# A change to a kernel

A Trainium2 kernel in raw Bass. Each change is traced through the code before it is run; then its result is given, and at the end why.

## The inputs

The reference program's inputs, by name, type and shape:

~~~text
x: float32 [8, 128, 128]
ctx_768: float32 [8, 77, 96]
g_xattn: float32 [2]
g_ffn: float32 [2]
L0_xattn_Wq: float32 [128, 1024]
L0_xattn_Wk: float32 [96, 1024]
L0_xattn_Wv: float32 [96, 1024]
L0_xattn_Wout: float32 [1024, 128]
L0_xattn_bout: float32 [128]
L0_ffn_Wr: float32 [128, 8]
L0_ffn_W1: float32 [8, 128, 512]
L0_ffn_W3: float32 [8, 128, 512]
L0_ffn_W2: float32 [8, 512, 128]
L1_xattn_Wq: float32 [128, 1024]
L1_xattn_Wk: float32 [96, 1024]
L1_xattn_Wv: float32 [96, 1024]
L1_xattn_Wo: float32 [1024, 128]
L1_xattn_bo: float32 [128]
L1_ffn_w_router: float32 [128, 8]
L1_ffn_w_gating: float32 [128, 8]
L1_ffn_w_gate: float32 [8, 128, 512]
L1_ffn_w_up: float32 [8, 128, 512]
L1_ffn_w_down: float32 [8, 512, 128]
~~~

## The kernel

This version passes the check below. Parts that the changes do not touch are left out, as marked.

~~~python
from contextlib import ExitStack
import numpy as np
import concourse.bass as bass
from concourse import mybir
F32 = mybir.dt.float32
F32R = mybir.dt.float32r
BF16 = mybir.dt.bfloat16
U32 = mybir.dt.uint32
ALU = mybir.AluOpType
ACT = mybir.ActivationFunctionType
AX = mybir.AxisListType
P = 128
D = 128
C = 96
B, S, M = 8, 128, 77
T = B * S
TT = T // P
# ... lines 18 to 21 left out
H1, DH1 = 16, 64
E, F = 8, 512
FT = F // P
TOPK = 2
CAP = max(1, -(-T * TOPK * 5 // (4 * E)))
# ... lines 27 to 59 left out
def keep_busy(pe, g, bank, n):
    for _ in range(n):
        pe.matmul(g.psum[:, bank, :], g.warm[:, 0:P], g.warm[:], start=True, stop=True)
# ... lines 63 to 95 left out
def prepare0(core, g, io):
    nc = core.nc
    with ExitStack() as stack:
# ... lines 99 to 118 left out
        pe_done, hi_done, lo_done = c.sem("a_pe"), c.sem("a_hi"), c.sem("a_lo")
# ... lines 120 to 165 left out
        def _(act):
# ... lines 167 to 171 left out
            for j in range(JOBS):
# ... lines 173 to 177 left out
                act.activation(to.hi, ps, ACT.Copy, scale=factor).then_inc(hi_done, 1)
            act.wait_ge(loaded["small"], 64)
            act.activation(g.gates[:], gates_raw[:], ACT.Tanh).then_inc(hi_done, 1)
# ... lines 181 to 196 left out
        def _(dve):
            step = Chain(dve, g.dve_steps)
            dve.memset(warm[:], 0.0).then_inc(warm_done, 1)
            for j in range(JOBS):
# ... lines 201 to 208 left out
                dve.wait_ge(hi_done, j + 1)
# ... lines 210 to 265 left out
PAIR = 2
def tiles_of(p):
    return slice(p * PAIR, (p + 1) * PAIR)
def route_stats(dve, own, g, t):
    own(dve.bn_stats(g.stats[:, t, :], g.x[:, t, :]))
def route_moments(dve, own, g, p):
    own.need()
    for t in range(p * PAIR, (p + 1) * PAIR):
# ... lines 274 to 284 left out
def route_normalise(eng, g, t):
    r = g.route
    eng.wait_ge(r.rstd_done, t // PAIR + 1)
    eng.tensor_scalar(r.xn[:, t, :], g.x[:, t, :], g.moments[:, t, 0:1], r.rstd[:, t:t + 1],
                      ALU.subtract, ALU.mult).then_inc(r.xn_done, 1)
def route_turn(pe, g, p):
    r = g.route
    pe.wait_ge(r.xn_done, PAIR * (p + 1))
    for i in range(PAIR):
        last = pe.transpose(r.turned_ps[:, i * P:(i + 1) * P], r.xn[:, p * PAIR + i, :], g.ident[:])
# ... lines 295 to 299 left out
def route_logits(pe, g, p):
# ... lines 301 to 303 left out
    for i in range(PAIR):
# ... lines 305 to 310 left out
def route_top(dve, own, g, p):
    r = g.route
    dve.wait_ge(r.clipped, p + 1)
    for t in range(p * PAIR, (p + 1) * PAIR):
        last = dve.max(r.top[:, t, :], r.logits[:, t, :])
    own(last)
def route_index(dve, own, g, p):
    r = g.route
    own.need()
    for t in range(p * PAIR, (p + 1) * PAIR):
        last = dve.max_index(r.index[:, t, :], r.top[:, t, :], r.logits[:, t, :])
    last.then_inc(r.best_done, 1)
def route_expert(eng, g, p):
    r = g.route
    eng.wait_ge(r.best_done, p + 1)
    eng.tensor_copy(r.expert[:, tiles_of(p), :], r.index[:, tiles_of(p), 0:TOPK]).then_inc(r.expert_done, 1)
def route_choose(dve, g, p):
# ... lines 328 to 330 left out
    for k in range(TOPK):
        last = dve.tensor_tensor(r.chosen[:, k, at, :], r.lane[:],
                                 r.expert[:, at, k:k + 1].to_broadcast([P, PAIR, E]), ALU.is_equal)
# ... lines 334 to 340 left out
def route_seen(eng, own, g, p):
# ... lines 342 to 345 left out
    own(eng.tensor_tensor(r.seen[:, p + 1, :], r.counted[:, p * PAIR, :], r.counted[:, p * PAIR + 1, :], ALU.add))
    own.need()
    eng.tensor_tensor(r.seen[:, p + 1, :], r.seen[:, p + 1, :], r.seen[:, p, :], ALU.add).then_inc(r.seen_done, 1)
def route_count(pe, g, p):
# ... lines 350 to 354 left out
    pe.matmul(pos_ps[:, 1:2, :], r.ones[:], r.counted[:, p * PAIR:p * PAIR + 1, :], start=False, stop=False)
    if p > 0:
        pe.wait_ge(r.seen_done, p)
    pe.matmul(pos_ps, r.ones[:], r.seen[:, p, :].unsqueeze(1).to_broadcast([P, PAIR, E]),
              start=False, stop=True).then_inc(r.pos_done, 1)
def route_places(dve, g, p):
    r = g.route
    dve.wait_ge(r.pos_done, p + 1)
    for k in range(TOPK):
# ... lines 364 to 387 left out
def route_scatter(pool, g, t, k):
    r = g.route
    pool.wait_ge(r.at_done, t // PAIR + 1)
    pool.indirect_dma_start(
        out=g.expert_in, out_offset=bass.IndirectOffsetOnAxis(ap=r.scatter_at[:, k, t:t + 1], axis=0),
        in_=r.xn[:, t, :], in_offset=None, bounds_check=SLOTS - 1,
        oob_is_err=False).then_inc(r.scattered, 16)
def alloc_routing(core, g):
# ... lines 396 to 399 left out
    r.xn, r.xnT = core.sb("xn0", [P, TT, D]), core.sb("xn0T", [D, PAIR * P])
    r.var, r.rstd = core.sb("ln_var1", [P, TT]), core.sb("ln_rstd1", [P, TT])
    r.gated_bias = core.sb("gated_bias0", [P, D])
    r.earlier, r.ones = core.sb("earlier", [P, P], BF16), core.sb("ones_bf", [P, P], BF16)
    r.lane = core.sb("lane", [P, PAIR, E])
    r.logits, r.top = core.sb("logits", [P, TT, E]), core.sb("top_logits", [P, TT, 8])
    r.index, r.expert = core.sb("top_index", [P, TT, 8], U32), core.sb("top_expert", [P, TT, TOPK])
    r.chosen = core.sb("chosen", [P, TOPK, TT, E])
    r.counted, r.seen = core.sb("counted", [P, TT, E], BF16), core.sb("seen", [P, TT // PAIR, E], BF16)
    r.places = core.sb("places", [P, TOPK, PAIR, E])
    r.pos, r.over, r.base, r.where_to = (
        core.sb(n, [P, TOPK, TT]) for n in ("pos", "over", "slot_base", "where_to"))
    r.scatter_at = core.sb("scatter_at", [P, TOPK, TT], U32)
    (r.wr_loaded, r.const_done, r.biased, r.x_done, r.var_done, r.rstd_done, r.xn_done, r.turned, r.turned_out,
     r.logits_done, r.clipped, r.best_done, r.expert_done, r.chosen_done, r.read_done, r.counted_done, r.seen_done, r.pos_done, r.placed, r.at_done, r.scattered) = (
        core.sem("r_" + n) for n in (
            "wr", "const", "biased", "x", "var", "rstd", "xn", "turned", "turnedout", "logits", "clipped", "best", "expert",
            "chosen", "read", "counted",
            "seen", "pos", "placed", "at", "scattered"))
    r.pool_steps = Steps(core.sem("r_pool_steps"))
    bank = g.psum[:, 7, :]
    r.back_ps, r.turned_ps = bank[:, 0:PAIR * D], bank[:, PAIR * D:PAIR * D + PAIR * P]
    r.logits_ps = bank[:, 0:PAIR * E].rearrange("p (t e) -> p t e", e=E)
    def pos_ps(p):
        at = g.psum[:, 0, :] if p == TT // PAIR - 2 else bank
        return at[:, PAIR * E:2 * PAIR * E].rearrange("p (t e) -> p t e", e=E)
    r.pos_ps = pos_ps
def attention0(core, g, io):
    nc = core.nc
    with ExitStack() as stack:
# ... lines 430 to 438 left out
        turned, hi_done, lo_done = c.sem("b_turned"), c.sem("b_hi"), c.sem("b_lo")
# ... lines 440 to 473 left out
        def _(pool):
# ... lines 475 to 480 left out
            constants(pool.memset(r.earlier[:], 1.0))
            constants(pool.affine_select(out=r.earlier[:], in_=r.earlier[:], compare_op=ALU.is_gt, fill=0.0,
                                         base=0, pattern=[[1, P]], channel_multiplier=-1))
            constants(pool.memset(r.ones[:], 1.0))
            constants(pool.memset(r.seen[:, 0, :], 0.0))
            constants(pool.iota(r.lane[:], pattern=[[0, PAIR], [1, E]], base=0, channel_multiplier=0,
                                allow_small_or_imprecise_dtypes=True))
            def step(turn, s):
                if exists(turn, s - 2):
                    u = s - 2
                    w = weights[u % 4][:, 0:KEYS]
                    pool.wait_ge(recip_done, unit(turn, u + 1))
                    pool.tensor_tensor(w, w, rden[:, u % 4:u % 4 + 1].to_broadcast([P, KEYS]),
                                       ALU.mult).then_inc(norm_done, 1)
                if turn == 0 and s == 3:
                    own(pool.tensor_scalar(r.gated_bias[:], g.bias0[:], g.gates[:, 0:1], None, ALU.mult))
                if turn == 0 and s in (5, 7, 9, 11):
                    at = tiles_of((s - 5) // 2)
                    own.need()
                    pool.tensor_tensor(g.x[:, at, :], g.x[:, at, :],
                                       r.gated_bias[:].unsqueeze(1).to_broadcast([P, PAIR, D]),
                                       ALU.add).then_inc(r.biased, 1)
                p = routed(turn)
                if p is not None:
                    if s == 10:
                        route_power(pool, g, p)
                    if s in (11, 12):
                        route_normalise(pool, g, p * PAIR + s - 11)
                p = late(turn)
                if p is not None and turn < TURNS:
                    if s == 3:
                        route_expert(pool, g, p)
                    if s == 6:
                        route_counted(pool, g, p)
                    if s == 7:
                        route_seen(pool, own, g, p)
                    if s == 13:
                        route_address(pool, own, g, p)
                    if s in (14, 15):
                        route_scatter(pool, g, p * PAIR, s - 14)
                    if s in (1, 2) and p > 0:
                        route_scatter(pool, g, p * PAIR - 1, s - 1)
                if turn == TURNS:
                    if s == 1:
# ... lines 525 to 532 stand in the diff
            steps(step)
        @block.tensor
        def _(pe):
            def values_product(turn, u, a, b):
                h = (u // 2) % H0
                for kt in range(a, b):
                    rows = P if kt < KT - 1 else KLAST
                    last = matmul3(pe, out_ps, g.values0[0:rows, kt, h * D:(h + 1) * D],
                                   weightsT[h % 2][0:rows, kt].view("p t q -> p (t q)"),
                                   start=h == 0 and kt == 0, stop=h == H0 - 1 and kt == KT - 1)
                return last
            def step(turn, s):
                if exists(turn, s):
                    q = g.xnT[:, (turn * 2 + s % 2) * P:(turn * 2 + s % 2 + 1) * P]
                    wait(pe, exp_done, unit(turn, s - 1))
                    for b in range(2):
                        last = matmul3(pe, scores(s)[:, b, :], q,
                                       g.keys0[:, s // 2, b * half:(b + 1) * half])
                    last.then_inc(scores_done, 1)
                if exists(turn, s - 2):
                    u = s - 2
                    pe.wait_ge(norm_done, unit(turn, u + 1))
                    if unit(turn, u) < 4:
                        pe.wait_ge(pad_done, 4)
                    for i, (a, b) in enumerate(CHUNKS):
                        wait(pe, lo_done, unit(turn, u - 1) * 2 + i + 1)
                        for kt in range(a, b):
                            last = pe.transpose(turned_bank(i)[:, (kt - a) * P:(kt - a + 1) * P],
                                                weights[u % 4][:, kt * P:(kt + 1) * P], g.ident[:])
                        last.then_inc(turned, 1)
                if s == 4 and exists(turn, s - 5):
                    pe.wait_ge(out_done, turn)
                    wait(pe, r.clipped, turn - 1)
                    for t in range(2):
                        last = pe.transpose(back_ps[:, t * D:(t + 1) * D], outT[:, t * P:(t + 1) * P], g.ident[:])
                    last.then_inc(back_done, 1)
                if s % 2 == 0 and exists(turn, s - 4):
                    pe.wait_ge(lo_done, unit(turn, s - 3) * 2 + 1)
                    if s == 4:
                        wait(pe, out_done, turn)
                    values_product(turn, s - 4, *CHUNKS[0])
                if s % 2 == 1 and exists(turn, s - 5):
                    pe.wait_ge(lo_done, unit(turn, s - 4) * 2 + 2)
                    values_product(turn, s - 5, *CHUNKS[1]).then_inc(pv_done, 1)
                p = routed(turn)
                if p is not None:
                    if s == 13:
                        wait(pe, r.read_done, p)
                        route_turn(pe, g, p)
                    if s == 15:
                        route_logits(pe, g, p)
                p = late(turn)
                if p is not None and turn < TURNS and s == 8:
                    pe.wait_ge(r.x_done, p + 2)
                    route_count(pe, g, p)
                if turn == TURNS and s == 3:
# ... lines 589 to 594 stand in the diff
                if s == 4 and exists(turn, s - 5):
                    act.wait_ge(pv_done, turn * H0)
                    act.copy(outT[:], out_ps).then_inc(out_done, 1)
                if exists(turn, s - 2):
                    u = s - 2
                    if u % 2 == 0:
                        wait(act, pv_done, turn * H0 + u // 2 - 1)
                    for i, (a, b) in enumerate(CHUNKS):
                        act.wait_ge(turned, unit(turn, u) * 2 + i + 1)
                        act.copy(weightsT[(u // 2) % 2].hi[:, a:b, u % 2, :],
                                 turned_bank(i)[:, 0:(b - a) * P].rearrange("p (k q) -> p k q", q=P)).then_inc(hi_done, 1)
                if exists(turn, s):
                    act.wait_ge(max_done, unit(turn, s + 1))
                    wait(act, turned, unit(turn, s - 3) * 2)
                    wait(act, recip_done, unit(turn, s - 3))
                    act.activation(weights[s % 4][:, 0:KEYS].rearrange("p (b n) -> p b n", b=2), scores(s),
                                   ACT.Exp, bias=neg_max[:, s % 2:s % 2 + 1],
                                   accum_out=den[:, s % 4:s % 4 + 1]).then_inc(exp_done, 1)
                if s == 14 and routed(turn) is not None:
                    route_copy(act, g, routed(turn))
            steps(step)
        @block.vector
        def _(dve):
            own = Own(dve, g.dve_steps)
            def step(turn, s):
                if exists(turn, s):
                    dve.wait_ge(scores_done, unit(turn, s + 1))
                    wait(dve, exp_done, unit(turn, s - 1))
                    dve.tensor_reduce(neg_max[:, s % 2:s % 2 + 1], scores(s), AX.XY, ALU.max,
                                      negate=True).then_inc(max_done, 1)
                if exists(turn, s - 2):
                    u = s - 2
                    for i, (a, b) in enumerate(CHUNKS):
                        dve.wait_ge(hi_done, unit(turn, u) * 2 + i + 1)
                        dve.tensor_tensor(weightsT[(u // 2) % 2].lo[:, a:b, u % 2, :],
                                          turned_bank(i)[:, 0:(b - a) * P].rearrange("p (k q) -> p k q", q=P),
                                          f32(weightsT[(u // 2) % 2].hi[:, a:b, u % 2, :]),
                                          ALU.subtract).then_inc(lo_done, 1)
                if exists(turn, s):
                    wait(dve, norm_done, unit(turn, s - 3))
                    dve.wait_ge(exp_done, unit(turn, s + 1))
                    dve.reciprocal(rden[:, s % 4:s % 4 + 1], den[:, s % 4:s % 4 + 1]).then_inc(recip_done, 1)
                if s == 5 and exists(turn, s - 6):
                    at = tiles_of(turn - 1)
# ... lines 639 to 644 left out
                if p is not None:
                    if s in (6, 7):
                        dve.wait_ge(r.x_done, turn)
                        route_stats(dve, own, g, p * PAIR + s - 6)
# ... lines 649 to 682 left out
def load_expert(sp, io, names, e, raw, loaded, which=(0, 1, 2)):
# ... lines 684 to 704 left out
EARLY_VALUES = 4
# ... lines 706 to 715 left out
def value_product(pe, g, n, ps):
    kt, odd = n // 2, n % 2
    for i in range(2):
        first = odd * (H1 // 2) + 4 * i
# ... lines 720 to 727 left out
def store_values(sp, g, n):
    for b, k, rows, at in value_segments(n):
        sp.dma_start(g.values1[b].rearrange("(h o k) d -> o k h d", o=2, k=M)[n % 2, k:k + rows],
                     g.staged_values[n % VALUE_RING][at:at + rows]).then_inc(g.values_stored[n % VALUE_RING], 16)
def wait_values(sp, g, b):
    end = ((b + 1) * M - 1) // P * 2 + 2
    for n in range(max(0, end - VALUE_RING), end):
        sp.wait_ge(g.values_stored[n % VALUE_RING], values_stored_by(n))
def dispatch(core, g, io):
    nc = core.nc
    with ExitStack() as stack:
        c = core.scope(stack)
        wo = g.wo1
        wqT, wkT = c.split("wq1T", [P, H1 // 2, D]), c.split("wk1T", [P, H1 // 2, C])
        wvT, wo_s = c.split("wv1T", [P, H1 // 2, C]), c.split("wo1s", [P, H1 // 2, D])
        where_from = c.sb("where_from", [P, TOPK, TT])
        lead, second, total = c.sb("lead", [P, TT]), c.sb("second", [P, TT]), c.sb("total", [P, TT])
        r, last_pair = g.route, TT // PAIR - 1
        wo_hi, wo_lo = c.sem("c_wohi"), c.sem("c_wolo")
        lead_done, second_done = c.sem("c_lead"), c.sem("c_second")
        pe_done, hi_done, lo_done = c.sem("c_pe"), c.sem("c_hi"), c.sem("c_lo")
        WV, WQ, WK, VO, VO_B, QK, QK_B = range(7)
        VALUES = 7
        JOBS = VALUES + EARLY_VALUES
        RAW = {WQ: (0, D), WK: (1, C), WV: (2, C)}
        RING = 3
        def slot(j):
            return g.psum[:, 2 * (j % RING):2 * (j % RING) + 2, :]
        def is_value(j):
            return j >= VALUES
        def evacuation(j):
            ps = slot(j)
            flat = ps.rearrange("p b n -> p (b n)").rearrange("p (h n) -> p h n", n=P)
            if j == WQ:
                return flat, wqT, 1.0
            if j in (WK, WV):
                return flat[:, :, 0:C], (wkT if j == WK else wvT), 1.0
            if j in (QK, QK_B):
                return ps[0:C].rearrange("p o (i d) -> p o i d", d=D), g.qk1[:, int(j == QK_B)], SCALE1
            i = j - VO
            return ps[0:C].rearrange("p o (h d) -> p o h d", d=D), \
                g.vo1.view("p (o h) d -> p o h d", o=2)[:, :, 4 * i:4 * i + 4, :], 1.0
        block = stack.enter_context(nc.Block())
        @block.sync
        def _(sp):
            sp.wait_ge(pe_done, WK + 1)
            for i in range(2):
                load_expert(sp, io, LAYER0_EXPERTS, i, g.expert_w[i], g.expert_w_loaded[i], (0, 1))
                load_expert(sp, io, LAYER0_EXPERTS, i, g.expert_w[i], g.expert_w2_loaded[i], (2,))
# ... lines 777 to 790 stand in the diff
        def _(act):
            def evacuate(j):
                act.wait_ge(pe_done, j + 1)
                if is_value(j):
                    value_copy(act, g, j - VALUES, slot(j)).then_inc(hi_done, 1)
                    return
                ps, to, factor = evacuation(j)
                act.activation(to.hi, ps, ACT.Copy, scale=factor).then_inc(hi_done, 1)
            act.wait_ge(g.wo1_loaded, 16)
            act.copy(wo_s.hi, wo[:]).then_inc(wo_hi, 1)
            evacuate(WV)
            evacuate(WQ)
            route_copy(act, g, last_pair)
            for j in (WK, VO, VO_B, QK):
                evacuate(j)
            act.wait_ge(lead_done, 1)
            act.activation(second[:], lead[:], ACT.Exp).then_inc(second_done, 1)
            for j in range(QK_B, JOBS):
                evacuate(j)
        @block.vector
        def _(dve):
            step, own = Chain(dve, g.dve_steps), Own(dve, g.dve_steps)
            def evacuate(j):
                ps, to, factor = evacuation(j)
                dve.wait_ge(hi_done, j + 1)
                if factor == 1.0:
                    dve.tensor_tensor(to.lo, ps, f32(to.hi), ALU.subtract).then_inc(lo_done, 1)
                else:
                    for o in range(2):
                        last = dve.scalar_tensor_tensor(out=to.lo[:, o], in0=ps[:, o], scalar=factor,
                                                        in1=f32(to.hi[:, o]), op0=ALU.mult, op1=ALU.subtract)
                    last.then_inc(lo_done, 1)
            for t in range(last_pair * PAIR, TT):
                route_stats(dve, own, g, t)
            route_moments(dve, own, g, last_pair)
            route_variance(dve, own, g, last_pair)
            for t in range(last_pair * PAIR, TT):
                route_normalise(dve, g, t)
            dve.wait_ge(wo_hi, 1)
            dve.tensor_tensor(wo_s.lo, wo[:], f32(wo_s.hi), ALU.subtract).then_inc(wo_lo, 1)
            evacuate(WV)
            route_clip(dve, g, last_pair)
            route_top(dve, own, g, last_pair)
            route_index(dve, own, g, last_pair)
            route_expert(dve, g, last_pair)
            route_choose(dve, g, last_pair)
            route_counted(dve, g, last_pair)
            evacuate(WQ)
            route_places(dve, g, last_pair)
            route_sum(dve, own, g, last_pair)
            route_over(dve, own, g, last_pair)
            route_address(dve, own, g, last_pair)
# ... lines 843 to 853 left out
            step(dve.tensor_tensor(g.token_weights[:], g.token_weights[:], r.over[:], ALU.mult))
            step(dve.tensor_scalar(g.token_weights[:], g.token_weights[:], g.gates[:, 2:3], None, ALU.mult))
            evacuate(QK_B)
        @block.tensor
        def _(pe):
            def free(j):
                if is_value(j - RING):
                    pe.wait_ge(hi_done, j - RING + 1)
                elif j >= RING:
                    pe.wait_ge(lo_done, j - RING + 1)
            def turn_weights(j):
                free(j)
                n, rows = RAW[j]
                pe.wait_ge(g.weights1_loaded[n], 32)
                flat = slot(j).rearrange("p b n -> p (b n)")
                for i in range(H1 // 2):
                    at = i * P % F
                    last = pe.transpose(flat[:, i * P:i * P + rows], g.weights1[n][i * P // F][0:rows, at:at + P],
                                        g.ident[0:rows, 0:rows])
                last.then_inc(pe_done, 1)
            def fold(j, lhs, rhs, part):
                free(j)
                for i in range(H1 // 4):
                    for odd in range(2):
                        at, pair = slice(odd * DH1, (odd + 1) * DH1), part * (H1 // 4) + i
                        last = matmul3(pe, slot(j)[0:C, odd, i * D:(i + 1) * D], lhs[at, pair, :], rhs[at, pair, :])
                last.then_inc(pe_done, 1)
            SPARE = 6
            turn_weights(WV)
            turn_weights(WQ)
            keep_busy(pe, g, SPARE, 3)
            route_turn(pe, g, last_pair)
            keep_busy(pe, g, SPARE, 2)
            route_logits(pe, g, last_pair)
            turn_weights(WK)
            pe.wait_ge(lo_done, WV + 1)
            pe.wait_ge(wo_lo, 1)
            fold(VO, wvT, wo_s, 0)
            route_count(pe, g, last_pair)
            fold(VO_B, wvT, wo_s, 1)
            pe.wait_ge(lo_done, WK + 1)
            fold(QK, wkT, wqT, 0)
            fold(QK_B, wkT, wqT, 1)
            pe.wait_ge(lo_done, VO_B + 1)
# ... lines 898 to 906 stand in the diff
        c = core.scope(stack)
        TILES, NT, FIRST, LIKE = SLOT_TILES, NSLOT, FIRST_SLOTS, LIKE_SLOTS
        parts = [[c.split(f"ews{i}_{n}", [P, F]) for n in range(3)] for i in range(2)]
        tokensT = [c.split(f"etokT{i}", [D, CAP]) for i in range(2)]
        silu = [c.sb(f"esilu{i}", [P, CAP]) for i in range(2)]
        hidden = [c.sb(f"ehidden{i}", [P, CAP]) for i in range(2)]
        hid = [c.split(f"ehid{i}", [P, FT, CAP]) for i in range(2)]
        down_out = c.sb("edownT", [D, CAP])
        result = g.expert_results
        raw, w_loaded, w2_loaded = g.expert_w, g.expert_w_loaded, g.expert_w2_loaded
        rows, r_loaded = g.expert_rows, g.expert_rows_loaded
        up_w_hi, up_w_lo, down_w_hi, down_w_lo = (c.sem("d_" + n) for n in ("uwhi", "uwlo", "dwhi", "dwlo"))
        stored = g.experts_stored
        turned, turned_hi, turned_lo = c.sem("d_turned"), c.sem("d_turnedhi"), c.sem("d_turnedlo")
        up_done, silu_done, mult_done = c.sem("d_up"), c.sem("d_silu"), c.sem("d_mult")
        hid_hi, hid_lo = c.sem("d_hidhi"), c.sem("d_hidlo")
        down_done, result_done = c.sem("d_down"), c.sem("d_result")
        down_copied, back_done = c.sem("d_downout"), c.sem("d_back")
        def turns(step, engine):
            for i in range(2):
                step(0, i)
            with engine.Fori(1, E // 2 - 1) as turn:
                for i in range(2):
                    step(turn, i)
            step(E // 2 - 1, 0)
            step(E // 2 - 1, 1, ahead=False)
        def up_bank(f, which):
            return g.psum[:, 2 * (f % 2) + which, 0:CAP]
        def down_ps(i):
            return g.psum[:, 5 + i % 2, 0:CAP]
        turned_ps = g.psum[:, 4, 0:CAP]
        back_ps = g.psum[:, 7, 0:NT * D].rearrange("p (s d) -> p s d", d=D)
        def before(turn, i):
            return isinstance(turn, int) and turn * 2 + i < 0
        block = stack.enter_context(nc.Block())
        @block.sync
        def _(sp):
            def load(e):
                i = e % 2
                sp.wait_ge(up_w_lo, e * 2 - 2)
                load_expert(sp, io, LAYER0_EXPERTS, e, raw[i], w_loaded[i], (0, 1))
                sp.wait_ge(turned, e - 1)
                move_slots(sp, g.expert_in, e, rows[i], r_loaded[i], False)
# ... lines 950 to 958 stand in the diff
                i = i % 2
                return pool.tensor_tensor(parts[i][n].lo, raw[i][n][:], f32(parts[i][n].hi), ALU.subtract)
            def up_low(turn, i, n):
                e = turn * 2 + i
                wait(pool, up_done, (e - 1) * FT)
                pool.wait_ge(up_w_hi, e * 2 + n + 1)
                low(i, n).then_inc(up_w_lo, 1)
            def step(turn, i, ahead=True):
                e = turn * 2 + i
                if ahead:
                    for n in range(2):
                        up_low(turn, i + 1, n)
                wait(pool, down_done, e - 1)
                pool.wait_ge(down_w_hi, e + 1)
                low(i, 2).then_inc(down_w_lo, 1)
            up_low(0, 0, 0)
            pool.wait_ge(up_w_lo, 2)
            turns(step, pool)
        @block.scalar
        def _(act):
            def split_weight(turn, i, n):
                e = turn * 2 + i
                act.wait_ge((w_loaded, w2_loaded)[n == 2][i % 2], (turn + (i // 2)) * (16 if n == 2 else 32)
                            + (16 if n == 2 else 32))
                if n == 0:
                    wait(act, up_done, (e - 1) * FT)
                if n == 2:
                    wait(act, down_done, e - 1)
                act.copy(parts[i % 2][n].hi, raw[i % 2][n][:]).then_inc(down_w_hi if n == 2 else up_w_hi, 1)
            def tokens_hi(turn, i):
                act.wait_ge(turned, turn * 2 + i + 1)
                act.copy(tokensT[i % 2].hi, turned_ps).then_inc(turned_hi, 1)
            def hidden_high(turn, i, f):
                if before(turn, i):
                    return
                e = turn * 2 + i
                if f == 0:
                    wait(act, down_done, e - 1)
                act.wait_ge(mult_done, e * FT + f + 1)
                act.copy(hid[i % 2].hi[:, f, :], hidden[f % 2][:]).then_inc(hid_hi, 1)
            def store(turn, i):
                if before(turn, i):
                    return
# ... lines 1002 to 1085 left out
        def _(pe):
# ... lines 1087 to 1132 left out
            keep_busy(pe, g, 5, 6)
# ... lines 1134 to 1138 left out
def combine(core, g, io):
    nc = core.nc
    with ExitStack() as stack:
        c = core.scope(stack)
        gathered = c.sb("gathered", [P, TT, TOPK, D])
# ... lines 1144 to 1149 left out
        pe_done, hi_done, lo_done = c.sem("v_pe"), c.sem("v_hi"), c.sem("v_lo")
        var_done, rstd_done, bias_done, pad_done = (c.sem("v_" + n) for n in ("var", "rstd", "bias", "pad"))
        xn_done, turned, x_hi = c.sem("v_xn"), c.sem("v_turned"), c.sem("v_xhi")
        VALUE = [4 + 3 * n for n in range(VALUE_JOBS - EARLY_VALUES)]
        JOBS = H1 + len(VALUE)
# ... lines 1155 to 1169 left out
        def _(pool):
# ... lines 1171 to 1178 left out
            for t in range(TT):
                for k in range(TOPK):
# ... lines 1181 to 1184 left out
                if t == TT - 3:
                    power(0)
            power(1)
            pool.wait_ge(bias_done, 1)
            for t in range(TT):
                pool.wait_ge(xn_done, t + 1)
                pool.tensor_tensor(g.x[:, t, :], g.x[:, t, :], gated_bias[:], ALU.add)
        @block.sync
        def _(sp):
            sp.wait_ge(pad_done, 2)
            for n, j in enumerate(VALUE):
                sp.wait_ge(hi_done, j + 1)
                store_values(sp, g, EARLY_VALUES + n)
                if n == 3:
                    for b in range(2):
                        wait_values(sp, g, b)
                        load_values(sp, g, b, b)
        @block.scalar
        def _(act):
            for j in range(JOBS):
                act.wait_ge(pe_done, j + 1)
                if j in VALUE:
                    value_copy(act, g, EARLY_VALUES + VALUE.index(j), value_slot).then_inc(hi_done, 1)
                else:
                    ps, to = keys(KEY.index(j))
                    act.copy(to.hi, ps).then_inc(hi_done, 1)
            for d in range(2):
                act.wait_ge(turned, d + 1)
                act.copy(g.xn1T.hi[:, half(d)], turned_ps(d)).then_inc(x_hi, 1)
        @block.vector
        def _(dve):
            step = Chain(dve, g.dve_steps)
            def keys_low(first, last):
                for h in range(first, last):
                    ps, to = keys(h)
                    dve.wait_ge(hi_done, KEY[h] + 1)
                    dve.tensor_tensor(to.lo, ps, f32(to.hi), ALU.subtract).then_inc(lo_done, 1)
            def variance(d):
                at = slice(d * HT, (d + 1) * HT)
                dve.tensor_scalar(var_eps[:, at], moments[:, at, 1], EPS, None, ALU.add).then_inc(var_done, 1)
            def normalise(d):
                dve.wait_ge(rstd_done, d + 1)
                for t in range(d * HT, (d + 1) * HT):
# ... lines 1228 to 1234 stand in the diff
                for k in range(TOPK):
                    step(dve.scalar_tensor_tensor(out=g.x[:, t, :], in0=gathered[:, t, k, :],
                                                  scalar=g.token_weights[:, k, t:t + 1], in1=g.x[:, t, :],
                                                  op0=ALU.mult, op1=ALU.add))
                step(dve.bn_stats(stats[:, t, :], g.x[:, t, :]))
                last = dve.bn_aggr(moments[:, t, :], stats[:, t, :])
# ... lines 1241 to 1248 stand in the diff
                dve.wait_ge(x_hi, d + 1)
                dve.tensor_tensor(g.xn1T.lo[:, half(d)], turned_ps(d), f32(g.xn1T.hi[:, half(d)]), ALU.subtract)
        @block.tensor
        def _(pe):
            def turn(d):
                for t in range(d * HT, (d + 1) * HT):
                    pe.wait_ge(xn_done, t + 1)
                    last = pe.transpose(turned_ps(d)[:, t % HT * P:(t % HT + 1) * P], xn[:, t, :], g.ident[:])
                last.then_inc(turned, 1)
            for j in range(JOBS):
                if j in VALUE:
                    n = VALUE.index(j)
                    if n > 0:
                        pe.wait_ge(hi_done, VALUE[n - 1] + 1)
                    last = value_product(pe, g, EARLY_VALUES + n, value_slot)
                else:
                    h = KEY.index(j)
                    wait(pe, lo_done, h - RING + 1)
                    for b in range(2):
                        last = matmul3(pe, key_slot(h)[:, b, 0:half_keys], g.qk1[:, h // 8, h % 2, h % 8 // 2, :],
                                       g.ctxT[:, b * half_keys:(b + 1) * half_keys])
                last.then_inc(pe_done, 1)
            pe.wait_ge(lo_done, H1)
            pe.wait_ge(hi_done, JOBS)
            keep_busy(pe, g, 0, 4)
            for d in range(2):
                turn(d)
                keep_busy(pe, g, 0, 6)
N1 = H1 * M
NT1 = -(-N1 // P)
LAST1 = N1 - (NT1 - 1) * P
def load_values(sp, g, b, i):
    rows = g.values1.rearrange("b n d -> (b n) d")[bass.ds(b * N1, N1), :]
    sp.dma_start(g.raw_values[i][:, 0:NT1 - 1, :],
                 rows[0:(NT1 - 1) * P, :].rearrange("(t p) d -> p t d", p=P)).then_inc(g.values_loaded[i], 16)
    sp.dma_start(g.raw_values[i][0:LAST1, NT1 - 1, :], rows[(NT1 - 1) * P:N1, :]).then_inc(g.values_loaded[i], 16)
def attention1(core, g, io):
    nc = core.nc
    with ExitStack() as stack:
        c = core.scope(stack)
        NT, LAST = NT1, LAST1
        CHUNKS = [(0, 4), (4, 8), (8, NT)]
        xnT, raw_values, values_loaded = g.xn1T, g.raw_values, g.values_loaded
# ... lines 1292 to 1295 left out
        neg_max = c.sb("neg_max1", [P, H1])
        den, rden = c.sb("den1", [P, H1]), c.sb("rden1", [P, H1])
# ... lines 1298 to 1303 left out
        turned, hi_done, lo_done = c.sem("e_turned"), c.sem("e_hi"), c.sem("e_lo")
        pv_done, x_part, x_done = c.sem("e_pv"), c.sem("e_xpart"), c.sem("e_x")
        GROUPS = [(0, 0, 6), (1, 6, PAIRED), (2, PAIRED, H1)]
        NC = len(CHUNKS)
        paired_ps = g.psum[:, 0:2, 0:6 * M].rearrange("p b (h k) -> p b h k", k=M)
        other_ps = g.psum[:, 2, 0:(H1 - PAIRED) * M].rearrange("p (h k) -> p h k", k=M)
# ... lines 1310 to 1326 left out
        def middle(turn, i, new):
            return (new or i == 0) and turn + i > 0
# ... lines 1329 to 1332 left out
        def _(sp):
            def step(turn, i, new, old):
                if new and old:
# ... lines 1336 to 1343 left out
        def _(pool):
            for i in range(2):
                pool.memset(weights[i][:, N1:NT * P], 0.0).then_inc(pad_done, 1)
            def step(turn, i, new, old):
                if not middle(turn, i, new):
# ... lines 1349 to 1352 left out
                pool.tensor_tensor(by_head[j], by_head[j], rden[:].unsqueeze(2).to_broadcast([P, H1, M]),
# ... lines 1354 to 1358 left out
        def _(act):
            def step(turn, i, new, old):
                b = turn * 2 + i
                if old:
                    wait(act, pv_done, b - 1)
                    for p, (a, z) in enumerate(CHUNKS):
                        act.wait_ge(turned, (b - 2) * NC + p + 1)
                        act.copy(weightsT.hi[:, a * P:z * P], chunk(p)).then_inc(hi_done, 1)
                if middle(turn, i, new):
# ... lines 1368 to 1370 left out
                if new:
                    act.wait_ge(max_done, b + 1)
                    wait(act, turned, (b - 1) * NC)
                    for h in range(PAIRED, H1):
# ... lines 1375 to 1382 left out
        def _(dve):
            def normalise(b, i):
                dve.wait_ge(exp_done, b * 2 + 2)
                dve.tensor_reduce(paired(den), shifted(i % 2), AX.X, ALU.add).then_inc(den_done, 1)
                dve.wait_ge(den_done, b + 1)
                wait(dve, norm_done, b)
                dve.reciprocal(rden[:], den[:]).then_inc(rden_done, 1)
            def step(turn, i, new, old):
                b = turn * 2 + i
                if middle(turn, i, new):
                    normalise(b - 1, i - 1)
                if old:
                    for p, (a, z) in enumerate(CHUNKS):
                        dve.wait_ge(hi_done, (b - 2) * NC + p + 1)
                        dve.tensor_tensor(weightsT.lo[:, a * P:z * P], chunk(p), f32(weightsT.hi[:, a * P:z * P]),
                                          ALU.subtract).then_inc(lo_done, 1)
                if new:
                    dve.wait_ge(scores_done, b + 1)
                    dve.tensor_reduce(paired(neg_max), paired_ps, AX.X, ALU.max, negate=True)
                    dve.tensor_reduce(neg_max[:, PAIRED:H1], other_ps, AX.X, ALU.max, negate=True).then_inc(max_done, 1)
                    dve.wait_ge(max_done, b + 1)
                    wait(dve, turned, (b - 1) * NC)
                    dve.tensor_tensor(shifted(i), paired_ps,
                                      paired(neg_max).unsqueeze(3).to_broadcast([P, 2, PAIRED // 2, M]),
                                      ALU.add).then_inc(sub_done, 1)
                if old and not new:
                    dve.wait_ge(x_done, b)
                    layernorm_stats(dve, Chain(dve, g.dve_steps), g.x, g.stats, g.moments,
                                    range(B - 2) if i == 0 else (B - 2,))
                if old:
                    dve.wait_ge(pv_done, b)
                    rows = g.x[:, b - 2, :]
                    dve.scalar_tensor_tensor(out=rows, in0=output(i)[:, 0:D], scalar=g.gates[:, 1:2], in1=rows,
                                             op0=ALU.mult, op1=ALU.add).then_inc(x_part, 1)
                    dve.wait_ge(x_part, b - 1)
                    dve.scalar_tensor_tensor(out=rows, in0=output(i)[:, D:2 * D], scalar=g.gates[:, 1:2], in1=rows,
                                             op0=ALU.mult, op1=ALU.add).then_inc(x_done, 1)
            turns(step, dve)
        @block.tensor
        def _(pe):
            def step(turn, i, new, old):
                b = turn * 2 + i
                if old:
                    pe.wait_ge(norm_done, b - 1)
                    for p, (a, z) in enumerate(CHUNKS):
                        for t in range(a, z):
                            last = pe.transpose(chunk(p)[:, (t - a) * P:(t - a + 1) * P],
                                                weights[i][:, t * P:(t + 1) * P], g.ident[:])
                        last.then_inc(turned, 1)
                if new:
                    q = xnT[:, b * P:(b + 1) * P]
                    wait(pe, sub_done, b)
                    for bank, a, z in GROUPS:
                        if bank == 2:
                            wait(pe, exp_done, b * 2 - 1)
                        last = matmul3(pe, g.psum[:, bank, 0:(z - a) * M], q,
                                       g.keys1[:, b, a:z, :].view("p h k -> p (h k)"))
                    last.then_inc(scores_done, 1)
                if b < 2:
                    keep_busy(pe, g, 6, (10, 6)[b])
# ... lines 1443 to 1448 stand in the diff
                            rows = P if t < NT - 1 else LAST
                            wT = weightsT[0:rows, t * P:(t + 1) * P]
                            pe.matmul(output(i), wT.hi, values[i][0:rows, t].rearrange("p w d -> p (w d)"),
                                      start=t == 0, stop=False)
                            last = pe.matmul(output(i)[:, 0:D], wT.lo, values[i][0:rows, t, 0, :],
                                             start=False, stop=t == NT - 1)
                    last.then_inc(pv_done, 1)
            pe.sem_inc(x_done, 2)
            pe.wait_ge(pad_done, 2)
            turns(step, pe)
def experts1(core, g, io, out):
    nc = core.nc
    with ExitStack() as stack:
        c = core.scope(stack)
        HALF = T // 2
        HT = TT // 2
        UNITS = FT * 2
        raw, w_loaded = g.expert_w, g.expert1_w_loaded
        xnT = c.split("xn2T", [D, T])
        routers_raw, routers = c.sb("routers", [D, P]), c.split("routers_s", [D, P])
        logitsT = c.sb("logitsT", [2 * E, T])
        top, probs = c.sb("top", [P, TT, 2]), c.sb("probs", [P, TT, 2, E])
        sums, rsums = c.sb("sums", [P, TT, 2]), c.sb("rsums", [P, TT, 2])
        both, bsum, rbsum = c.sb("both", [P, TT, E]), c.sb("bsum", [P, TT]), c.sb("rbsum", [P, TT])
        mix = c.sb("mix", [P, E, TT])
        mixT = c.sb("mixT", [E * TT, P])
        parts = [[c.split(f"fws{i}_{n}", [P, F]) for n in range(3)] for i in range(2)]
        silu = [c.sb(f"fsilu{i}", [P, HALF]) for i in range(2)]
        hidden = [c.sb(f"fhidden{i}", [P, HALF]) for i in range(2)]
        hid = [c.split(f"fhid{i}", [P, FT, T]) for i in range(2)]
        spread = [c.sb(f"spread{i}", [P, T]) for i in range(2)]
        mixed = [c.sb(f"mixed{i}", [D, HALF]) for i in range(2)]
        total = c.sb("total_out", [D, T])
        up_w_hi, up_w_lo, down_w_hi, down_w_lo = (c.sem("f_" + n) for n in ("uwhi", "uwlo", "dwhi", "dwlo"))
        zeroed, logitsT_done, logitsT_out = c.sem("f_zero"), c.sem("f_logitsT"), c.sem("f_logitsTout")
        logits_done, shifted, exp_done = (c.sem("f_" + n) for n in ("logits", "shifted", "exp"))
        mix_done, mix_turned, mixT_done, mix_stored = (c.sem("f_" + n) for n in ("mix", "mixturned", "mixT", "mixst"))
        spread_loaded = [c.sem(f"f_spread{i}") for i in range(2)]
        up_done, silu_done, mult_done = c.sem("f_up"), c.sem("f_silu"), c.sem("f_mult")
        hid_hi, hid_lo = c.sem("f_hidhi"), c.sem("f_hidlo")
        down_done, mixed_done, sum_done = c.sem("f_down"), c.sem("f_mixed"), c.sem("f_sum")
        back_done, x_done, stored = c.sem("f_back"), c.sem("f_x"), c.sem("f_stored")
        def up_bank(u, which):
            return g.psum[:, 2 * ((u + (u > 1)) % 3) + which, :]
# ... lines 1493 to 1708 left out
        def _(pe):
# ... lines 1710 to 1742 left out
            keep_busy(pe, g, 5, 18)
# ... lines 1744 to 1765 left out
def alloc(core, nc):
# ... lines 1767 to 1769 left out
    g.psum = core.stack.enter_context(nc.psum_tensor("ps_all", [P, 8, BANK], F32))
# ... lines 1771 to 1788 left out
    g.gather_at = core.sb("gather_at", [P, TOPK, TT], U32)
    g.token_weights = core.sb("token_weights", [P, TOPK, TT])
# ... lines 1791 to 1793 left out
    g.values1 = nc.dram_tensor("values1", [B, H1 * M, D], F32, kind="Internal").ap()
# ... lines 1795 to 1798 left out
    g.wo1, g.wo1_loaded = core.sb("wo1", [P, H1 // 2, D]), core.sem("ld_wo1")
# ... lines 1800 to 1803 left out
def flamingo(nc, io, out):
# ... lines 1805 to 1807 left out
    with ExitStack() as stack:
        core = Core(nc, stack)
# ... lines 1810 to 1817 left out
        with ExitStack() as layer1:
            c1 = core.scope(layer1)
            g.folds = c1.sb("folds", [P, 4 * H1 * D], F32R)
            part = [g.folds[0:C, i * H1 * D:(i + 1) * H1 * D] for i in range(4)]
            g.qk1 = Split(part[0], part[1]).view("p (a o i d) -> p a o i d", a=2, o=2, d=D)
            g.vo1 = Split(part[2], part[3]).view("p (h d) -> p h d", d=D)
            g.staged_values = [c1.sb(f"vstage{i}", [P, H1 // 2, D]) for i in range(VALUE_RING)]
# ... lines 1825 to 1829 left out
            g.keys1 = c1.split("keys1", [D, B, H1, M])
# ... lines 1831 to 1851 left out
~~~

## The check

Each version is built for the chip and then run in the instruction-level simulator with its race detector on. The run must end, and the outputs must be finite and agree with the reference within bounds. A version can fail by a data race, a semaphore race, a deadlock, NaN or inf, wrong values, a read of memory that it has not written, or a refusal by the build. The simulator fills memory that was never written with NaN and refuses most reads of bytes that still belong to an earlier tile.

## Change 1, to the kernel above

~~~diff
--- before.py
+++ after.py
@@ -525,8 +525,6 @@
                         route_expert(pool, g, p)
                         route_counted(pool, g, p)
                         route_seen(pool, own, g, p)
-                    if s in (2, 3):
-                        route_scatter(pool, g, p * PAIR - 1, s - 2)
                     if s == 4:
                         route_address(pool, own, g, p)
             pool.wait_ge(g.expert_in_zeroed, 16 * E)
@@ -589,6 +587,7 @@
                     pe.wait_ge(exp_done, TURNS * UNITS)
                     route_count(pe, g, p)
             steps(step)
+            keep_busy(pe, g, 0, 10)
         @block.scalar
         def _(act):
             def step(turn, s):
@@ -777,14 +776,15 @@
             sp.wait_ge(r.scattered, 16 * TT * TOPK)
             for i in range(2):
                 move_slots(sp, g.expert_in, i, g.expert_rows[i], g.expert_rows_loaded[i], False)
-            sp.wait_ge(hi_done, VALUES + 1)
-            store_values(sp, g, 0)
+            for n in range(2):
+                sp.wait_ge(hi_done, VALUES + n + 1)
+                store_values(sp, g, n)
         @block.gpsimd
         def _(pool):
-            t = (last_pair - 1) * PAIR
+            t = (last_pair - 1) * PAIR - 1
             route_scatter(pool, g, t, 0)
             route_power(pool, g, last_pair)
-            for i in range(1, 2 * PAIR * TOPK):
+            for i in range(1, (2 * PAIR + 1) * TOPK):
                 route_scatter(pool, g, t + i // TOPK, i % TOPK)
             pool.wait_ge(r.scattered, 16 * TT * TOPK)
         @block.scalar
@@ -898,9 +898,6 @@
             for j in range(VALUES, JOBS):
                 free(j)
                 value_product(pe, g, j - VALUES, slot(j)).then_inc(pe_done, 1)
-            keep_busy(pe, g, SPARE, 4)
-            pe.wait_ge(r.scattered, 16 * TT * TOPK)
-            keep_busy(pe, g, SPARE, 6)
 def experts0(core, g, io):
     nc = core.nc
     with ExitStack() as stack:
@@ -950,9 +947,9 @@
                 sp.wait_ge(down_w_lo, e - 1)
                 load_expert(sp, io, LAYER0_EXPERTS, e, raw[i], w2_loaded[i], (2,))
             for e in range(2, E):
+                if e < EARLY_VALUES:
+                    store_values(sp, g, e)
                 load(e)
-                if e % 2 == 0:
-                    store_values(sp, g, e // 2)
         @block.gpsimd
         def _(pool):
             def low(i, n):
@@ -1228,7 +1225,7 @@
                     dve.tensor_scalar(xn[:, t, :], g.x[:, t, :], moments[:, t, 0:1], rstd[:, t:t + 1],
                                       ALU.subtract, ALU.mult).then_inc(xn_done, 1)
             dve.tensor_scalar(gated_bias[:], g.bias1[:], g.gates[:, 1:2], None, ALU.mult).then_inc(bias_done, 1)
-            KEYS_BY = (3, 5, 7, 9, 11, 13, 15, H1)
+            KEYS_BY = (3, 5, 7, 9, 11, 13, 15, 15)
             for t in range(TT):
                 keys_low(KEYS_BY[t - 1] if t else 0, KEYS_BY[t])
                 dve.wait_ge(got[t], 16 * TOPK)
@@ -1241,8 +1238,7 @@
                 if t % HT == HT - 1:
                     step(last)
                     variance(t // HT)
-                if t == TT - 2:
-                    normalise(0)
+            normalise(0)
             keys_low(KEYS_BY[-1], H1)
             normalise(1)
             for d in range(2):
@@ -1443,6 +1439,8 @@
                 if old:
                     pe.wait_ge(v_lo, b - 1)
                     wait(pe, x_done, b - 1)
+                    if not new:
+                        keep_busy(pe, g, 6 + i, 8 - 4 * i)
                     for p, (a, z) in enumerate(CHUNKS):
                         pe.wait_ge(lo_done, (b - 2) * NC + p + 1)
                         for t in range(a, z):
~~~

### Trace

1. The diff in order.
   - attention0, Pool, turn TURNS: the scatters of tile `p * PAIR - 1` at s 2 and 3 go. Touches `r.scattered`, `g.expert_in`, `r.xn`.
   - attention0, PE: `keep_busy(pe, g, 0, 10)` after `steps(step)`. Touches PSUM bank 0.
   - dispatch, SP: stores n = 0 and 1 instead of 0 only. Touches `g.staged_values`, `hi_done`, `values_stored`.
   - dispatch, Pool: the scatters start one tile earlier, ten in all instead of eight.
   - dispatch, PE: two warming runs on bank 6 and a wait on `r.scattered` go.
   - experts0, SP: stores n = 2 and 3 at e = 2 and 3, before `load(e)`; formerly n = 1, 2, 3 after the loads at e = 2, 4, 6.
   - combine, DVE: `KEYS_BY` ends in 15, and `normalise(0)` moves after the tile loop.
   - attention1, PE: `keep_busy(pe, g, 6 + i, 8 - 4 * i)` on steps that are old and not new.

2. Scatter count. T = 1024, TT = 8, so there are four pairs and `last_pair` = 3. The definition of `late` is left out; the indices fit p = turn - 2 with TURNS = 4. In turns 2 and 3, `s in (14, 15)` scatters tiles 0 and 2, and `s in (1, 2) and p > 0` scatters tile 1. That is 3 tiles × 2 = 6 DMAs. Dispatch starts at t = (3 - 1) * 2 - 1 = 3. It issues i = 0, then i = 1..9, and the last is t = 3 + 9 // 2 = 7, k = 1. That gives 10 DMAs on tiles 3..7. The sum is 16, or 256 on `r.scattered`, exactly `16 * TT * TOPK`. No tile is lost or doubled.

3. Does tile 3 still have its address and rows in dispatch? `route_scatter` waits `r.at_done >= 3 // 2 + 1 = 2`, and `r.xn`, `r.scatter_at` are allocated on `core`, outside the attention scope. `r.xn[:, 3]` is not rewritten by dispatch, whose `route_normalise` covers tiles 6 and 7. The move holds.

4. The new PE tail in attention0. `keep_busy` issues `pe.matmul(g.psum[:, bank, :], ..., start=True, stop=True)` ten times, with bank = 0. The output is the whole bank, all 128 partitions and all columns. Who else uses bank 0 at the end of this block?
   - The score banks: their definition is left out, but `pe.wait_ge(exp_done, TURNS * UNITS)` before the last count covers the final exponentials.
   - `pos_ps(p)`: `at = g.psum[:, 0, :] if p == TT // PAIR - 2 else bank`. For p = 2 the places are in bank 0, columns 16 to 31.

5. Is p = 2 live here? On PE at `turn == TURNS and s == 3`, `route_count(pe, g, p)` runs with p = 2. Its last matmul into `pos_ps` increments `r.pos_done` to 3. On DVE, `route_places` does `dve.wait_ge(r.pos_done, p + 1)`, that is 3, and then works through `for k in range(TOPK)`. Its body is left out, but the wait and the name make it the consumer of the counts. Pool's `route_address` for the same pair at turn TURNS, s == 4 needs those places, so the DVE read falls in this block, not in dispatch.

6. Does PE wait for that read before the ten matmuls? The PE step function is printed in full. After the count at s = 3:
   - s = 4, `exists(4, -1)` holds: `pe.wait_ge(out_done, 4)`, `wait(pe, r.clipped, 3)`, two transposes into `back_ps`, then `back_done`.
   - s = 4, `exists(4, 0)` is false, so no product.
   - s = 5 and later: no unit exists, `routed` has no pair left for PE, and the count is not repeated.
   
   Then `keep_busy(pe, g, 0, 10)` begins.

7. Can one of those two waits imply the read?
   - `out_done` 4 comes from `act.copy(outT[:], out_ps)`, after `act.wait_ge(pv_done, turn * H0)`. `pv_done` comes from PE's own product at s = 3, which waits only on `lo_done`. The last low parts are produced by DVE at s = 0 and 1 of this turn, before the count of pair 2 can exist. Neither ACT nor that chain waits on the places.
   - `r.clipped` 3 is the clip of pair 2's logits. The top, index, expert, choose and counted stages all follow it, and `route_count` follows those. It precedes `pos_done` 3.
   
   `r.read_done` is waited only at s = 13 of a routed turn, and `r.placed` and `r.at_done` are waited nowhere in the printed PE step. No edge goes from DVE's read of bank 0 back to PE.

8. Could the block's end supply it? The matmuls are inside the `@block.tensor` function, before its end, so a barrier between blocks comes too late.

9. The consequence in the machine. With `pos_done` at 3 DVE starts its reads of bank 0, while PE goes on to the transposes and then writes the same columns. `g.warm` feeds those writes, so overtaken positions would be replaced by the warming product. The Trainium skill's PSUM page also says that a TensorE write and a VectorE read on one bank × quadrant at the same time raise a collision, whatever the addresses, and asks for a semaphore guard by bank. On a schedule where DVE is quick the values survive, but the pair stays unordered.

10. Stores of early values. Dispatch waits `hi_done >= 8`, then 9. ACT's `hi_done` follows job order 0..10, so n = 1 is staged by job 8, count 9. In experts0, n = 2 and 3 were staged in dispatch jobs 9 and 10. All of 0..3 are stored once, and the per-slot totals are unchanged. `VALUE_RING` is left out, but each slot's increments still arrive in n order.

11. The removed wait on `r.scattered` in dispatch PE: SP and Pool both keep `wait_ge(r.scattered, 16 * TT * TOPK)`, and SP's precedes `move_slots`. PE itself reads none of the scattered rows in the printed dispatch code.

12. combine. At t = 7, `keys_low(15, 15)` is empty; after the loop `keys_low(15, H1)` does key 15, so `lo_done` still reaches 16. `normalise(0)` waits `rstd_done` 1 from `power(0)`, issued by Pool after tile 5's gathers with no need of `xn_done`. Pool's bias additions wait on `xn_done` only after both powers. No cycle arises.

13. attention1. The added run is for b = 8 (bank 6, 8 matmuls) and b = 9 (bank 7, 4). `wait(pe, x_done, b - 1)` stands before it. With the initial 2, x_done = 7 means step 6's DVE reads of `output(0)` are finished, and 8 means step 7's of `output(1)`. The definition of `output` is left out; if it is bank 6 + i, the bank is free and the product restarts with `start=t == 0`.

14. Weighing. Scatters, stores, keys and the attention1 tail show no fault in the printed lines. The finding is in attention0: PE's ten whole-bank writes of bank 0 follow the count of pair 2 with no wait on DVE's reading of `pos_ps(2)`. That lack of order holds on every schedule, so a detector based on ordering should report it before wrong numbers matter. The forecast is a data race on PSUM bank 0; the residual doubt is the omitted body of `route_places`.

Verdict before the run: it fails with a data race (chance of passing: 6 in 100).

### Result

The version failed with a data race.

~~~text
PsumBankConflict: PSUM bank conflict (core 0): PE WRITE(ps_all) and the earlier DVE READ(ps_all) both use PSUM bank 0, partitions 0-31, and nothing orders them: the earlier instruction is DVE instruction #344 and engine PE is only synchronized with DVE instructions through #342.
Prior Instruction I-3583 : DVE TensorTensor out=[dt.float32@sb_places_set+16:[[32, 128], [1, 16]]] in=[dt.float32@ps_all_set+16:[[4096, 128], [1, 16]], dt.float32@sb_chosen_set+96:[[128, 128], [1, 16]]] op=AluOpType.mult  update:S[r_read]++1
Current Instruction I-2302 :  PE Matmult out=[dt.float32@ps_all_set:[[4096, 128], [1, 512]]] in=[dt.bfloat16@sb_warm_set:[[512, 128], [1, 512]], dt.bfloat16@sb_warm_set:[[512, 128], [1, 128]]] start_tensor_calc=True stop_tensor_calc=True tile_size=(128, 128) tile_position=(0, 0) 
~~~

## Trying a fix

Steps 5 to 7 found this fault. The DVE TensorTensor reading `ps_all_set+16` (#344) is pair 2's k = 1 read; PE knows DVE through #342. That read updates `r_read`, so PE must wait for `r.read_done` before the added bank 0 matmuls. The s == 13 wait suggests one increment per pair, hence 3.

~~~diff
--- before.py
+++ after.py
@@ -588,4 +588,5 @@
                     route_count(pe, g, p)
             steps(step)
+            pe.wait_ge(r.read_done, TT // PAIR - 1)
             keep_busy(pe, g, 0, 10)
         @block.scalar
~~~

The count 3 should order all ten bank 0 writes after DVE's reads for pairs 0 to 2. DVE needs only PE work issued before this wait, so no deadlock is expected. Pair 3 is read in dispatch, so the count cannot depend on it. The doubt is the left-out increment line, which could count more than once per pair, and a later fault in stores, combine or attention1 that this race hid. Chance of passing: 88 in 100.

The patched version passed the check.

The pass confirms that one wait at 3 orders the ten bank 0 writes after pair 2's reads, and supports the guess of one increment per pair, whose line is left out. It cures the fault in the simulator; the patched version was not run on a chip. All ten matmuls stay, but they can no longer overlap DVE's reading of the places. No hunk was tested alone.

## Why change 1 failed

The rule, from the Trainium skill's PSUM page: two engines' accesses to one bank × quadrant need a semaphore between them, whatever the addresses. An overlap on a chip raises a collision and can return wrong data. Before the change PE issued nothing to bank 0 after pair 2's count in this block; its next write there, `turn_weights(WV)`, came in dispatch, behind the block's end.

The trace in hindsight. The forecast was right. Steps 4 to 7 decided it: bank 0 from `pos_ps(2)`, then the check that neither `out_done` 4 nor `r.clipped` 3 implies the read. Recounted: 6 + 10 = 16 scatters, 256 on `r.scattered`; `x_done` 7 and 8 in the attention1 tail.

Step 5 inferred the reader from the name `route_places`, its body being left out; the message confirms it. Step 2 guessed `late` as turn - 2, step 13 left `output` open and step 10 left `VALUE_RING` open. The patched version keeps those moved scatters, stores and warming runs, so the simulator pass supports them there, though it settles nothing about a chip.

To carry over. When warming matmuls are added at the end of a PE stream, list every read or write by another engine of the PSUM bank they overwrite, in the quadrants they write, including small regions that borrow the bank for one iteration. For each, find the wait or barrier that puts the matmuls after that access, since a wait on an earlier stage of the same chain does not cover it.
